# A change to a kernel

A Trainium2 kernel in raw Bass. Each change is traced through the code before it is run; then its result is given, and at the end why.

## The inputs

From the reference program:

~~~python
kernel_name = 'mk_gnn_ffn_d1_gnn_r8_678a8a'
~~~

The reference program's inputs, by name, type and shape:

~~~text
x: float32 [6250, 256]
src: int32 [100000]
dst: int32 [100000]
L0_gnn_w_in: float32 [256, 256]
L0_gnn_b_in: float32 [256]
L0_gnn_ln1_g: float32 [2, 256]
L0_gnn_ln1_b: float32 [2, 256]
L0_gnn_ln2_g: float32 [2, 256]
L0_gnn_ln2_b: float32 [2, 256]
L0_gnn_wq: float32 [2, 256, 256]
L0_gnn_bq: float32 [2, 256]
L0_gnn_wk: float32 [2, 256, 256]
L0_gnn_bk: float32 [2, 256]
L0_gnn_wv: float32 [2, 256, 256]
L0_gnn_bv: float32 [2, 256]
L0_gnn_wo: float32 [2, 256, 256]
L0_gnn_bo: float32 [2, 256]
L0_gnn_w1: float32 [2, 256, 1024]
L0_gnn_b1: float32 [2, 1024]
L0_gnn_w2: float32 [2, 1024, 256]
L0_gnn_b2: float32 [2, 256]
L0_ffn_attention_mask: float32 [8, 1, 1, 512]
L0_ffn_wr: float32 [256, 1]
L0_ffn_br: float32 [1]
L0_ffn_w1: float32 [256, 1024]
L0_ffn_b1: float32 [1024]
L0_ffn_w2: float32 [1024, 256]
L0_ffn_b2: float32 [256]
~~~

## The kernel

This version passes the check below. Parts that the changes do not touch are left out, as marked.

~~~python
from contextlib import ExitStack
import concourse.bass as bass
from concourse import mybir
ALU = mybir.AluOpType
ACT = mybir.ActivationFunctionType
AX = mybir.AxisListType
F32 = mybir.dt.float32
BF16 = mybir.dt.bfloat16
I32 = mybir.dt.int32
P = 128
N, D = 6250, 256
E = 100000
H, DH = 8, 32
FF = 1024
# ... lines 15 to 20 left out
BLOCKS = -(-N // P)
LAST = N - (BLOCKS - 1) * P
G = 8
# ... lines 24 to 26 left out
SC = -(-STEPS // P)
ENDS = 2 * STEPS
ETILES = ENDS // P
assert ENDS % P == 0
MERGES = ETILES + BLOCKS - 1
KV = 2 * D
QC = D + 2 * H
SELW = P + 2
ZM = 40
PAD_DST = 50000
class Phase(ExitStack):
    def __init__(self, nc):
        super().__init__()
        self.nc, self.semaphores = nc, []
# ... lines 41 to 49 left out
class Progress:
    def __init__(self, nc, ctx, name, lanes):
        self.sems = [ctx.semaphore(f"{name}_{i}") for i in range(lanes)]
        self.base = [0] * lanes
        self.steps = ()
    def begin(self, steps):
        self.steps = tuple(steps)
        self.place = {s: i + 1 for i, s in enumerate(self.steps)}
        assert len(self.place) == len(self.steps)
        self.told = [0] * len(self.sems)
    def end(self, turns):
        for i, t in enumerate(turns):
            self.base[i] += t * len(self.steps)
    def at(self, turn, step):
        lane, k, c = turn
        value = self.base[lane] + c * len(self.steps) + self.place[step]
        return value if k is None else k * len(self.steps) + value
    def wait(self, eng, turn, step, beside=None):
        if beside is not None:
            wait_beside(eng, beside, self.sems[turn[0]], self.at(turn, step))
        else:
            eng.wait_ge(self.sems[turn[0]], self.at(turn, step))
    def last_of(self, *steps):
        return max(steps, key=lambda s: self.place[s])
    def wait_turn(self, eng, turn, beside=None):
        lane, k, c = turn
        value = self.base[lane] + c * len(self.steps)
        value = value if k is None else k * len(self.steps) + value
        if beside is not None:
            wait_beside(eng, beside, self.sems[lane], value)
        else:
            eng.wait_ge(self.sems[lane], value)
    def tick(self, ins, turn, step):
        lane = turn[0]
        assert self.steps[self.told[lane] % len(self.steps)] == step, (step, self.steps[self.told[lane] % len(self.steps)])
        self.told[lane] += 1
        ins.then_inc(self.sems[lane], 1)
        return ins
def wait_beside(eng, plain, sem, value):
    if not isinstance(value, int):
        value = eng.to_reg(value)
        eng.wait_ge(plain, 1)
    eng.wait_ge(sem, value)
def bc(ap, shape):
    return ap.broadcast_to(shape)
def plan_steps(nc, src, dst, dram, keep):
    with Phase(nc) as ctx:
        def sb(name, shape, dt=F32):
            return ctx.enter_context(nc.sbuf_tensor("plan_" + name, shape, dt))
        def ps(name, shape, dt=F32):
            return ctx.enter_context(nc.psum_tensor("plan_" + name, shape, dt))
        def sem(name):
            return ctx.semaphore("plan_" + name)
# ... lines 103 to 113 left out
        step = sb("step", [P, SC])
# ... lines 115 to 137 left out
        last = sb("last", [P, SC, P])
# ... lines 139 to 142 left out
        pt = [ps(f"pt{i}", [P, 3, P]) for i in range(2)]
# ... lines 144 to 162 left out
        s_first = sem("first")
# ... lines 164 to 179 left out
        def _(dve):
            def link(ins, name=None):
                ins.then_inc(s_v, 1)
# ... lines 183 to 238 left out
            link(v.tensor_tensor(last[:, :, 0:P - 1], dg[:, :, 0:P - 1], dg[:, :, 1:P], ALU.not_equal), "last")
# ... lines 240 to 242 left out
            for j in range(SC):
                dve.wait_ge(s_turned, j + 1)
                v.tensor_copy(tab_i[:, j * P:(j + 1) * P], pt[j % 2][:, 0, :]).then_inc(s_taken, 1)
                v.tensor_copy(tab_c[:, j * P:(j + 1) * P], pt[j % 2][:, 1, :]).then_inc(s_taken, 1)
                v.tensor_copy(tab_l[:, j * P:(j + 1) * P], pt[j % 2][:, 2, :]).then_inc(s_taken, 1)
# ... lines 248 to 266 left out
        at = count["at"]
        @block.gpsimd
        def _(pool):
# ... lines 270 to 282 left out
            g.indirect_dma_start(eg[:, :], None, dram["ends"][0:ENDS].rearrange("(t p) -> t p", p=P),
                                 bass.IndirectOffsetOnAxis(ap=etile_i[:, 0:1], axis=0)).then_inc(s_egather, 16)
        @block.sync
        def _(sp):
# ... lines 287 to 312 left out
            sp.dma_start(dram["last"], tab_l[:, :]).then_inc(s_store, 16)
# ... lines 314 to 318 left out
        def _(pe):
# ... lines 320 to 323 left out
            pe.wait_ge(s_v, at["last"])
            for j in range(SC):
# ... lines 326 to 329 left out
                t.transpose(pt[j % 2][:, 2, :], last[:, j, :], keep["ident"][:, :]).then_inc(s_turned, 1)
# ... lines 331 to 333 left out
            t.transpose(pe3[:, :], erel[:, :], keep["ident"][:, :]).then_inc(s_eturn, 1)
def constants(nc, keep):
    with Phase(nc) as ctx:
# ... lines 337 to 342 left out
        def _(pool):
            g = nc.gpsimd
            g.memset(keep["ident"][:, :], 0.0).then_inc(s_a, 1)
# ... lines 346 to 354 left out
            nc.vector.tensor_copy(keep["part"][:, :], part_i[:, :])
# ... lines 356 to 359 left out
QBUFS = 2
ABUFS = 4
def later(turn, n):
    lane, k, c = turn
    g = 4 * c + lane + n
    return (g % 4, k, g // 4)
def is_first(turn):
    return turn[1] is None and turn[0] == 0 and turn[2] == 0
def edge_pass(nc, layer, dram, keep):
    with Phase(nc) as ctx:
        def sb(name, shape, dt=F32):
            return ctx.enter_context(nc.sbuf_tensor(f"edge{layer}_{name}", shape, dt))
        def ps(name, shape, dt=F32):
            return ctx.enter_context(nc.psum_tensor(f"edge{layer}_{name}", shape, dt))
        def sem(name):
            return ctx.semaphore(f"edge{layer}_{name}")
        acc, ends, qc = keep["acc"], keep["ends"], keep["qc"]
        kv = sb("kv", [P, 2, G, KV])
# ... lines 378 to 381 left out
        last = sb("last", [P, 4, G])
# ... lines 383 to 400 left out
        s_row = [[sem(f"rows{i}_{j}") for j in range(G)] for i in range(2)]
        dve_p = Progress(nc, ctx, f"edge{layer}_dve", 4)
        act_p = Progress(nc, ctx, f"edge{layer}_act", 4)
        pe_p = Progress(nc, ctx, f"edge{layer}_pe", 4)
        dve_steps = ["spread"]
# ... lines 406 to 413 left out
        def fill(sems, depth, turn):
            lane, k, c = turn
            if depth == 4:
                return sems[lane], (16 * (c + 1) if k is None else k * 16 + 16 * (c + 1))
            n = 2 * c + lane // 2
            return sems[lane % 2], (16 * (n + 1) if k is None else k * 32 + 16 * (n + 1))
# ... lines 420 to 429 left out
        def number(turn, scale):
            lane, k, c = turn
            g = (4 * c + lane) * scale
            return g if k is None else k * (4 * scale) + g
        block = ctx.enter_context(nc.Block())
        @block.sync
        def _(sp):
# ... lines 437 to 443 left out
            def load_rel(turn, wait=True):
                if wait:
                    dve_p.wait(sp, later(turn, -2), "spread", beside=s_clear)
# ... lines 447 to 449 left out
            def load_rest(turn, wait=True):
                if wait:
                    before = later(turn, -4)
                    dve_p.wait(sp, before, f"value{PAIRS - 1}", beside=s_clear)
                    act_p.wait(sp, before, f"ends{G - 1}", beside=s_clear)
                slot = turn[0]
                s = s_table[slot]
                for tab, name in ((col, "col"), (last, "last")):
                    sp.dma_start(tab[:, slot, :], dram[name][:, bass.ds(number(turn, G), G)]).then_inc(s, 16)
# ... lines 459 to 461 left out
            def load_flags(turn, wait=True):
                if wait:
                    dve_p.wait(sp, later(turn, -2), "top", beside=s_clear)
                s = fill(s_flags, 2, turn)[0]
                for w in range(2):
                    rows = dram["flags"][w][bass.ds(number(turn, G), G), :].unsqueeze(1)
                    sp.dma_start(flags[:, turn[0] % 2, w, :], bc(rows, [G, H, P])).then_inc(s, 16)
# ... lines 469 to 493 left out
        def _(pool):
            def rows(turn, first=False):
                lane = turn[0] % 2
                for j in range(G):
                    if j == 0:
                        wait_beside(pool, s_clear, *fill(s_idx, 4, turn))
                    if not first:
                        pe_p.wait(pool, later(turn, -2), f"sums{j}", beside=s_clear)
                    nc.gpsimd.indirect_dma_start(
                        kv[:, lane, j, :], None, dram["kv"],
                        bass.IndirectOffsetOnAxis(ap=idx[:, turn[0], j:j + 1], axis=0)).then_inc(s_row[lane][j], 16)
# ... lines 505 to 512 left out
        def _(dve):
# ... lines 514 to 518 left out
            def spread_of(turn, first=False):
                if not first:
                    pe_p.wait(dve, later(turn, -2), f"q{PAIRS - 1}")
# ... lines 522 to 524 left out
            def table(turn, times=3):
                lane, k, c = turn
                value = 48 * (c + 1)
                dve.wait_ge(s_table[lane], value if k is None else k * 48 + value)
            def body(turn, first=False, end=False):
                before = None if first else later(turn, -1)
                for what, m in WEAVE:
                    lane = turn[0] % 2
                    if what == "product":
                        pe_p.wait(dve, turn, f"q{m}")
# ... lines 535 to 552 left out
            def scan_up(turn):
# ... lines 554 to 556 left out
                dve.wait_ge(s_flags[lane % 2], value if k is None else k * 64 + value)
                pe_p.wait(dve, turn, "score_t")
                dve_p.tick(v.tensor_tensor_scan(up[:, :], flags[:, lane % 2, 0, :], pst, -BIG, ALU.add, ALU.max),
                           turn, "up")
            def rest(turn, what, m, earliest=False):
# ... lines 562 to 566 left out
                elif what == "weigh":
                    table(turn)
                    pe_p.wait(dve, turn, "max_t")
# ... lines 570 to 573 left out
                elif what == "tail":
                    if not earliest:
                        pe_p.wait(dve, later(turn, -1), f"sums{2 * m + 1}")
# ... lines 577 to 580 left out
                    if m == 0:
                        act_p.wait(dve, turn, "weights")
# ... lines 583 to 592 left out
        def _(pe):
            t = nc.tensor
            pe.wait_ge(s_clear, 1 + ABUFS)
            def q_at(turn, m):
                if m == 0:
                    lane, k, c = turn
                    value = 48 * (c + 1)
                    wait_beside(pe, s_clear, s_table[lane], value if k is None else k * 48 + value)
# ... lines 601 to 603 left out
            def spread_q(turn, m, at, first=False):
# ... lines 605 to 608 left out
                elif not first:
                    dve_p.wait(pe, later(turn, -1), f"product{m + PAIRS - QBUFS}")
                for j in (2 * m, 2 * m + 1):
                    mm = t.matmul(psq[m % QBUFS][:, j % 2, :], spread[:, turn[0] % 2, j * P:(j + 1) * P],
                                  qc[:, bass.ds(at[j % 2], D)], start=True, stop=True)
                pe_p.tick(mm, turn, f"q{m}")
            def body(turn, first=False, end=False):
                for what, m in WEAVE:
# ... lines 617 to 625 left out
                    elif what == "turn":
                        dve_p.wait(pe, turn, f"score{PAIRS - 1}", beside=s_clear)
# ... lines 628 to 630 left out
            def rest(turn, what, m, earliest=False):
                lane = turn[0] % 2
                if what == "top":
                    dve_p.wait(pe, turn, "top", beside=s_clear)
                    pe_p.tick(t.transpose(psm, top[:, :], keep["ident"][0:G * H, 0:G * H]), turn, "max_t")
                elif what == "tail":
                    dve_p.wait(pe, turn, f"value{m}")
                    for j in (2 * m, 2 * m + 1):
                        if j >= ABUFS:
                            act_p.wait(pe, turn, f"ends{j - ABUFS}")
                        elif not earliest:
                            act_p.wait(pe, later(turn, -1), f"ends{j + G - ABUFS}")
# ... lines 643 to 656 left out
        def _(act):
# ... lines 658 to 662 left out
            def rest(turn, what, m, places, earliest=False):
                lane = turn[0] % 2
                if what == "top":
                    lane_, k, c = turn
                    value = 48 * (c + 1)
                    wait_beside(act, s_clear, s_table[lane_], value if k is None else k * 48 + value)
# ... lines 669 to 673 left out
                elif what == "tail":
                    if m + 1 < PAIRS:
                        places[m + 1] = columns_at(turn, m + 1)
                    for j in (2 * m, 2 * m + 1):
                        at = places[m][j % 2]
                        if j > 0 or not earliest:
                            act_p.wait(act, turn if j else later(turn, -1), f"acc{(j - 1) % G}")
                        pe_p.wait(act, turn, f"sums{j}")
# ... lines 682 to 694 left out
def merge_ends(nc, layer, dram, keep):
    with Phase(nc) as ctx:
        def sb(name, shape, dt=F32):
            return ctx.enter_context(nc.sbuf_tensor(f"merge{layer}_{name}", shape, dt))
        def ps(name, shape, dt=F32):
            return ctx.enter_context(nc.psum_tensor(f"merge{layer}_{name}", shape, dt))
        def sem(name):
            return ctx.semaphore(f"merge{layer}_{name}")
        ends, qc, ident = keep["ends"], keep["qc"], keep["ident"]
# ... lines 704 to 709 left out
        part = sb("part", [P, 2, QC - D + H])
        rows = sb("rows", [P, ETILES * QC])
        one_hot = sb("one_hot", [P, 2, P])
        eregs = sb("eregs", [1, P, 2], I32)
        pt = [ps(f"t{i}", [P, 512]) for i in range(2)]
# ... lines 715 to 720 left out
        dve_p = Progress(nc, ctx, f"merge{layer}_dvep", 2)
        pe_p = Progress(nc, ctx, f"merge{layer}_pep", 2)
# ... lines 723 to 732 left out
        def number(turn):
            lane, k, c = turn
            return 2 * c + lane if k is None else k * 2 + (2 * c + lane)
# ... lines 736 to 741 left out
        def _(dve):
            v = nc.vector
            def link(ins, name=None):
                ins.then_inc(s_v, 1)
# ... lines 746 to 778 left out
            def body(turn):
                lane = turn[0]
                pe_p.wait_turn(dve, turn)
# ... lines 782 to 785 left out
                pe_p.wait(dve, turn, "summed")
# ... lines 787 to 792 left out
        at = count["at"]
# ... lines 794 to 798 left out
        def _(pe):
# ... lines 800 to 802 left out
            for u in range(ETILES):
# ... lines 804 to 806 left out
                t.transpose(pt[u % 2][:, 0:P], ends[:, 0, cut], ident[:, :])
                t.transpose(pt[u % 2][:, P:D], ends[:, 1, cut], ident[:, :])
                for i, row in enumerate((ends[0:H, 2, cut], closing[:, cut], up[:, cut])):
                    mm = t.transpose(pt[u % 2][:, D + i * H:D + (i + 1) * H], row, ident[0:H, 0:H])
                mm.then_inc(s_turned, 1)
            pe.wait_ge(s_v, at[f"row{ETILES - 1}"])
            pe.wait_ge(s_regs, 16)
            def body(turn):
                lane = turn[0]
                at_ = pe.value_load(eregs[0:1, bass.ds(number(turn), 1), 0:1], min_val=0, max_val=(ETILES - 1) * QC)
                dve_p.wait(pe, turn, "one_hot")
                pe_p.tick(t.matmul(pm[lane][:, :], one_hot[:, lane, :], rows[:, bass.ds(at_, QC)],
                                   start=True, stop=True), turn, "summed")
            pairs_of(pe, body)
# ... lines 821 to 838 stand in the diff
        def sb(name, shape, dt=F32):
            return ctx.enter_context(nc.sbuf_tensor(f"{kind}_{name}", shape, dt))
        def ps(name, shape, dt=F32):
            return ctx.enter_context(nc.psum_tensor(f"{kind}_{name}", shape, dt))
        def sem(name):
            return ctx.semaphore(f"{kind}_{name}")
        acc, qc, ident, self_ = keep["acc"], keep["qc"], keep["ident"], keep["self"]
        x = sb("x", [P, 2, D])
        h = sb("h", [P, 2, D])
        xn = sb("xn", [P, 2, D])
        xt = sb("xt", [P, 2, D])
        st = sb("st", [P, 2, 6])
        mv = sb("mv", [P, 2, 2])
        var = sb("var", [P, 2, 1])
        minus_half = sb("minus_half", [P, 2, 1])
        half_bits = sb("half_bits", [P, 2, 1], I32)
        yy = sb("yy", [P, 2, 1])
# ... lines 856 to 861 stand in the diff
            n = vec.shape[0] // P
            t = sb(name, [P, n])
            loads.append((t[:, :], vec.rearrange("(c p) -> p c", p=P)))
            return t
        def row_of(name, vec, into=None):
            n = vec.shape[0]
            t = sb(name, [P, n]) if into is None else into
            loads.append((t[:, 0:n] if into is None else into, vec.partition_broadcast(P)))
            return t
        def mat_of(name, mat, into=None):
            c = mat.shape[0] // P
            t = sb(name, [P, c, mat.shape[1]])[:, :, :] if into is None else into
# ... lines 874 to 878 left out
        if kind != "last":
# ... lines 880 to 886 left out
            kv_out = sb("kv_out", [P, 2, KV])
        if kind != "first":
# ... lines 889 to 892 left out
            w_2 = mat_of("w_2", a["L0_gnn_w2"][layer])
# ... lines 894 to 898 left out
            ab = sb("ab", [P, 2, 3, P])
            agg = sb("agg", [P, 2, D])
            zm = sb("zm", [P, 2, 2 * H])
# ... lines 902 to 906 left out
            z2 = sb("z2", [P, 2, H])
            has = sb("has", [P, 2, H])
            hid = sb("hid", [P, 2, FF])
        if kind == "last":
            f_1 = mat_of("f_1", a["L0_ffn_w1"])
            f_b1 = col_of("f_b1", a["L0_ffn_b1"])
            f_2 = mat_of("f_2", a["L0_ffn_w2"])
            f_b2 = row_of("f_b2", a["L0_ffn_b2"])
# ... lines 915 to 920 stand in the diff
        s_h = [sem(f"h{i}") for i in range(2)]
        s_v = [sem(f"v{i}") for i in range(2)]
        s_hout = [sem(f"h_out{i}") for i in range(2)]
        s_kvout = [sem(f"kv_out{i}") for i in range(2)]
        def norm_steps(tag):
            return [f"{tag}_{s}" for s in
                    ["stats", "moments", "var", "minus_half", "bits", "guess"] +
                    [f"{x}{n}" for n in range(NEWTON) for x in ("square", "newton")] + ["normed"]]
        dve_steps = {
            "norm_in": norm_steps("in"), "project_in": ["h"], "norm_q": norm_steps("q"),
            "qkv_out": ["kv", "q", "qk", "self"],
            "sums_in": ["h_b", "agg", "zm", "top", "has", "below_m", "below_s"],
            "merge": ["z_scaled", "e_has", "z_sum", "z_inv", "by", "agg_scaled", "v_scaled", "merged"],
            "attended": ["attended"],
            "norm_ff": norm_steps("ff") + ["h_b2"] + (["h_x"] if kind == "last" else []),
            "ffn_out": ["ffn"], "norm_out": norm_steps("out"),
# ... lines 937 to 977 stand in the diff
            b = (2 * c + lane) * scale
            return b if k is None else k * (2 * scale) + b
        def landed(eng, sems, turn, beside=None):
            lane, k, c = turn
            value = 16 * (c + 1) if k is None else k * 16 + 16 * (c + 1)
            if beside is None:
                eng.wait_ge(sems[lane], value)
            else:
                wait_beside(eng, beside, sems[lane], value)
        def stored_before(eng, sems, turn):
            lane, k, c = turn
            if k is not None or c > 0:
                eng.wait_ge(sems[lane], 16 * c if k is None else k * 16 + 16 * c)
        block = ctx.enter_context(nc.Block())
        @block.sync
        def _(sp):
            def load(turn, first=False, rows=P):
                lane = turn[0]
                before = later(turn, -2)
                at = bass.ds(number(turn, P), rows)
                full = bass.ds(number(turn, P), P)
                if kind != "middle":
                    if not first:
                        dve_p.wait(sp, before, "in_normed" if kind == "first" else "h_x", beside=s_zero)
                    sp.dma_start(x[0:rows, lane, :], a["x"][at, :]).then_inc(s_x[lane], 16)
                if kind != "first":
                    if not first:
# ... lines 1005 to 1032 stand in the diff
                    landed(sp, s, (0, None, BLOCKS // 2))
                    landed(sp, s, (1, None, BLOCKS // 2 - 1))
        @block.gpsimd
        def _(pool):
            with nc.allow_non_contiguous_dma(reason="biases and gains as columns"):
                for tile_, source in loads:
                    pool.dma_start(tile_, source).then_inc(s_weights, 16)
        @block.vector
        def _(dve):
            v = nc.vector
            def step(ins, turn, name):
                dve_p.tick(ins, turn, name)
                dve_p.wait(dve, turn, name)
            def norm(turn, rows, tag):
                i = turn[0]
                dve_p.tick(v.bn_stats(out=st[:, i, :], in_=rows), turn, f"{tag}_stats")
                dve_p.wait(dve, turn, f"{tag}_stats", beside=s_weights)
# ... lines 1050 to 1057 left out
                for n in range(NEWTON):
                    step(v.scalar_tensor_tensor(out=yy[:, i, :], in0=rs[:, i, :], scalar=minus_half[:, i, 0:1],
                                                in1=rs[:, i, :], op0=ALU.mult, op1=ALU.mult),
                         turn, f"{tag}_square{n}")
                    step(v.scalar_tensor_tensor(out=rs[:, i, :], in0=yy[:, i, :], scalar=1.5, in1=rs[:, i, :],
                                                op0=ALU.add, op1=ALU.mult), turn, f"{tag}_newton{n}")
                step(v.tensor_scalar(xn[:, i, :], rows, mv[:, i, 0:1], rs[:, i, 0:1], ALU.subtract, ALU.mult),
                     turn, f"{tag}_normed")
            def heads(ap):
                return ap.rearrange("p (h d) -> p h d", h=H)
            def per_head(ap):
                return bc(ap.unsqueeze(2), [P, H, DH])
            def do(turn, stage):
                i = turn[0]
                xi, hi, prod = x[:, i, :], h[:, i, :], pt[i][:, D:2 * D]
                if stage == "norm_in":
                    landed(dve, s_x, turn)
                    norm(turn, xi, "in")
                elif stage == "project_in":
                    stored_before(dve, s_hout, turn)
                    pe_p.wait(dve, turn, "in_p")
                    step(v.tensor_tensor(hi, prod, b_in[:, :], ALU.add), turn, "h")
                elif stage == "norm_q":
                    norm(turn, hi, "q")
                elif stage == "qkv_out":
                    pe_p.wait(dve, turn, "qkv")
                    stored_before(dve, s_kvout, turn)
                    q = qc[:, bass.ds(number(turn, QC), D)]
                    dve_p.tick(v.tensor_tensor(kv_out[:, i, :], ph[i][:, D:3 * D], b_qkv[:, D:3 * D], ALU.add),
                               turn, "kv")
                    step(v.tensor_tensor(q, ph[i][:, 0:D], b_qkv[:, 0:D], ALU.add), turn, "q")
                    dve_p.tick(v.tensor_tensor(tmp[:, i, :], q, kv_out[:, i, 0:D], ALU.mult), turn, "qk")
                    dve_p.wait(dve, turn, "qk", beside=s_weights)
                    step(v.tensor_reduce(self_[:, bass.ds(number(turn, H), H)], heads(tmp[:, i, :]), AX.X, ALU.add),
                         turn, "self")
                elif stage == "sums_in":
                    landed(dve, s_h, turn)
                    if kind == "middle":
                        stored_before(dve, s_hout, turn)
                    dve_p.tick(v.tensor_tensor(hi, h_in[:, i, :], b_o[:, :], ALU.add), turn, "h_b")
                    pe_p.wait(dve, turn, "acc_t")
# ... lines 1099 to 1108 stand in the diff
                    step(v.tensor_scalar(has[:, i, :], z, 0.5, None, ALU.is_ge), turn, "has")
                    dve_p.tick(v.tensor_tensor(dd[:, i, 0:H], m, mx[:, i, :], ALU.subtract), turn, "below_m")
                    dve_p.tick(v.tensor_tensor(dd[:, i, H:2 * H], own, mx[:, i, :], ALU.subtract), turn, "below_s")
                elif stage == "merge":
                    def both(ap):
                        return ap.rearrange("p (c h) -> p c h", c=2)
                    z, m = zm[:, i, 0:H], zm[:, i, H:2 * H]
                    act_p.wait(dve, turn, "exp")
                    dve_p.tick(v.tensor_tensor(zz[:, i, :], z, ee[:, i, 0:H], ALU.mult), turn, "z_scaled")
                    step(v.tensor_tensor(both(eh[:, i, :]), both(ee[:, i, :]), bc(has[:, i, :].unsqueeze(1), [P, 2, H]),
                                         ALU.mult), turn, "e_has")
                    step(v.tensor_tensor(z2[:, i, :], zz[:, i, :], ee[:, i, H:2 * H], ALU.add), turn, "z_sum")
                    step(v.reciprocal(zz[:, i, :], z2[:, i, :]), turn, "z_inv")
                    step(v.tensor_tensor(both(zm[:, i, :]), both(eh[:, i, :]), bc(zz[:, i, :].unsqueeze(1), [P, 2, H]),
# ... lines 1123 to 1129 left out
                elif stage == "attended":
                    pe_p.wait(dve, turn, "attend")
                    step(v.tensor_tensor(hi, hi, prod, ALU.add), turn, "attended")
                elif stage == "norm_ff":
                    norm(turn, hi, "ff")
                    step(v.tensor_tensor(hi, hi, b_2[:, :], ALU.add), turn, "h_b2")
                    if kind == "last":
                        landed(dve, s_x, turn)
                        dve_p.tick(v.tensor_tensor(hi, hi, xi, ALU.add), turn, "h_x")
                elif stage == "ffn_out":
                    pe_p.wait(dve, turn, "ffn_2")
                    if kind == "last":
                        dve_p.wait(dve, turn, "h_x")
                        step(v.tensor_tensor(tmp[:, i, :], hi, prod, ALU.add), turn, "ffn")
                    else:
                        step(v.tensor_tensor(hi, hi, prod, ALU.add), turn, "ffn")
# ... lines 1146 to 1164 stand in the diff
            blocks_of(dve, do)
        @block.tensor
        def _(pe):
            t = nc.tensor
            def turn_rows(turn, rows, name):
                for half in range(2):
                    mm = t.transpose(pt[turn[0]][:, half * P:(half + 1) * P], rows[:, half * P:(half + 1) * P],
                                     ident[:, :])
                pe_p.tick(mm, turn, name)
            def project(turn, w, name):
                for half in range(2):
                    mm = t.matmul(pt[turn[0]][:, D:2 * D], xt[:, turn[0], half * P:(half + 1) * P], w[:, half, :],
                                  start=(half == 0), stop=(half == 1))
                pe_p.tick(mm, turn, name)
            def hidden(turn, w, name):
                i = turn[0]
                for c in range(FF // P):
                    for half in range(2):
                        mm = t.matmul(ph[i][:, c * P:(c + 1) * P], w[:, half, c * P:(c + 1) * P],
# ... lines 1184 to 1194 stand in the diff
                i = turn[0]
                if stage in ("norm_in", "norm_q", "norm_ff", "norm_out"):
# ... lines 1197 to 1203 stand in the diff
                    act_p.wait(pe, turn, "q_x")
                    for at, n in ((0, 512), (512, D)):
                        for half in range(2):
# ... lines 1207 to 1218 stand in the diff
                elif stage == "attend":
                    act_p.wait(pe, turn, "agg_x")
                    project(turn, w_o, "attend")
                elif stage == "ffn_1":
# ... lines 1223 to 1234 stand in the diff
        def _(act):
            s = nc.scalar
            def do(turn, stage):
                i = turn[0]
                if stage in ("norm_in", "norm_out", "turn_agg"):
                    tag = {"norm_in": "in", "norm_out": "out", "turn_agg": "agg"}[stage]
                    pe_p.wait(act, turn, f"{tag}_t")
                    act_p.tick(s.copy(xt[:, i, :], pt[i][:, 0:D]), turn, f"{tag}_x")
                elif stage in ("norm_q", "norm_ff"):
                    tag, g, b = ("q", g1, b1n) if stage == "norm_q" else ("ff", g2, b2n)
                    pe_p.wait(act, turn, f"{tag}_t")
                    for half in range(2):
                        cut = slice(half * P, (half + 1) * P)
# ... lines 1248 to 1256 stand in the diff
                    name, func, bias = (("gelu", ACT.Gelu, b_1) if stage == "ffn_1" else
                                        ("gelu_out", ACT.Gelu_apprx_tanh, f_b1))
                    for c in range(FF // P):
                        if c % BANK == 0:
                            pe_p.wait(act, turn, f"{stage}_{c // BANK}")
                        cut = slice(c * P, (c + 1) * P)
                        act_p.tick(s.activation(hid[:, i, cut], ph[i][:, cut], func, bias=bias[:, c:c + 1]),
                                   turn, f"{name}{c}")
            act.wait_ge(s_weights, 16 * len(loads))
            blocks_of(act, do)
def select_and_store(nc, dram, keep, out):
    with Phase(nc) as ctx:
        def sb(name, shape, dt=F32):
            return ctx.enter_context(nc.sbuf_tensor(f"final_{name}", shape, dt))
        def sem(name):
            return ctx.semaphore(f"final_{name}")
        acc, qc, gates = keep["acc"], keep["qc"], keep["gates"]
# ... lines 1274 to 1279 left out
        part = sb("part", [P, 1])
        ones = sb("ones", [P, P])
        before = sb("before", [P, P])
# ... lines 1283 to 1295 left out
        rows = sb("rows", [P, 7, D])
# ... lines 1297 to 1299 left out
        prior = ctx.enter_context(nc.psum_tensor("final_prior", [P, BLOCKS], F32))
# ... lines 1301 to 1304 left out
        s_prior = sem("prior")
# ... lines 1306 to 1308 left out
        SPAN = 7
# ... lines 1310 to 1320 left out
        def _(dve):
            v = nc.vector
            def link(ins, name=None):
                ins.then_inc(s_v, 1)
# ... lines 1325 to 1380 left out
        at = count["at"]
        @block.tensor
        def _(pe):
            t = nc.tensor
            for i, n in enumerate(need):
# ... lines 1386 to 1391 left out
                t.matmul(total[:, :], ones[:, :], part[:, :], start=True, stop=True).then_inc(s_total, 1)
        @block.sync
        def _(sp):
            for n in range(BLOCKS // SPAN):
                sp.wait_ge(s_v, at[f"rows{n}"])
                r = rows if n % 2 == 0 else rows2
                first = n * SPAN * P
# ... lines 1399 to 1401 left out
                else:
# ... lines 1403 to 1405 left out
                    sp.dma_start(out[first + whole:N, :], r[0:LAST, SPAN - 1, :]).then_inc(s_out[n % 2], 16)
            sp.wait_ge(s_out[0], 16 * 5)
            sp.wait_ge(s_out[1], 16 * 3)
def build(nc, a, out):
    with ExitStack() as ctx:
        def sb(name, shape, dt=F32):
            return ctx.enter_context(nc.sbuf_tensor(name, shape, dt))
        def dr(name, shape, dt=F32):
            return nc.dram_tensor(name, shape, dt).ap()
        keep = {"ident": sb("ident", [P, P]), "cols": sb("cols", [P, SELW]), "part": sb("part", [P, 1]),
                "ecol": sb("ecol", [P, P]), "self": sb("self", [P, BLOCKS * H]), "gates": sb("gates", [P, BLOCKS])}
        dram = {"src": dr("src_padded", (TILES * P,), I32), "dst": dr("dst_padded", (TILES * P,), I32),
                "ends": dr("step_ends", (SC * P * 2,)), "regs": dr("step_regs", (SC * P, 2), I32),
                "rel": dr("step_rel", (SC * P, P), BF16), "flags": dr("step_flags", (2, SC * P, P)),
                "idx": dr("step_src", (P, SC * P), I32), "col": dr("step_col", (P, SC * P)),
                "last": dr("step_last", (P, SC * P)), "eregs": dr("end_regs", (P, 2), I32),
                "h": dr("h", (BLOCKS * P, D)), "kv": dr("kv", (BLOCKS * P, KV))}
        constants(nc, keep)
        plan_steps(nc, a["src"], a["dst"], dram, keep)
        keep["qc"] = sb("qc", [P, BLOCKS * QC])
        keep["acc"] = sb("acc", [P, 3, (BLOCKS + 1) * P])
        clear_sums(nc, keep)
        node_pass(nc, "first", a, dram, keep)
        for layer in range(LAYERS):
            with nc.sbuf_tensor(f"ends{layer}", [P, 3, ENDS], F32) as ends:
# ... lines 1431 to 1455 left out
~~~

## The check

Each version is built for the chip and then run in the instruction-level simulator with its race detector on. The run must end, and the outputs must be finite and agree with the reference within bounds. A version can fail by a data race, a semaphore race, a deadlock, NaN or inf, wrong values, a read of memory that it has not written, or a refusal by the build. The simulator fills memory that was never written with NaN and refuses most reads of bytes that still belong to an earlier tile. The race detector takes semaphore waits and drains, with what follows from them, as order. Queue order serves between TensorE's matmuls and transposes, except in the row-tile case below; on another engine it does not order a compute instruction's write after an earlier compute instruction's read, whatever the distance. It also counts as data races, when nothing orders them, two engines on one PSUM bank and 32-partition quadrant, reads included; two matmuls from different row tiles of one tiling mode into one bank and quadrant; and two Pool instructions in which different Q7 cores both read or both write the same 16 partitions, the cores being counted from each operand's start partition. A wait on an engine's compute instruction covers its earlier compute instructions. Most reads of SBUF or PSUM bytes last written under another tensor's name are refused, padding included.

## Change 1, to the kernel above

~~~diff
--- before.py
+++ after.py
@@ -821,18 +821,32 @@
 RSQRT_GUESS = 0x5F3759DF
 NEWTON = 3
 BANK = 4
+ROLES = {"next": 1, "new": 0, "old": -1, "older": -2}
 WEAVES = {
-    "first": (("old", "norm_q"), ("old", "qkv"), ("new", "norm_in"), ("old", "qkv_out"), ("new", "project_in")),
-    "middle": (("new", "sums_in"), ("old", "ffn_2"), ("new", "merge"), ("old", "ffn_out"), ("new", "turn_agg"),
-               ("new", "attend"), ("old", "norm_q"), ("new", "attended"), ("old", "qkv"), ("new", "norm_ff"),
-               ("new", "ffn_1"), ("old", "qkv_out")),
-    "last": (("new", "sums_in"), ("old", "ffn_2"), ("new", "merge"), ("old", "ffn_out"), ("new", "turn_agg"),
-             ("new", "attend"), ("old", "norm_out"), ("new", "attended"), ("old", "out_1"), ("new", "norm_ff"),
-             ("old", "gate"), ("old", "out_2"), ("old", "y_out"), ("new", "ffn_1")),
+    "first": (("older", "qkv"), ("new", "norm_in"), ("new", "project"), ("older", "qkv_out"),
+              ("old", "project_in"), ("old", "norm_q")),
+    "middle": (("new", "sums_in"), ("new", "merge"), ("older", "qkv"), ("older", "qkv_out"), ("new", "turn_agg"),
+               ("new", "attend"), ("old", "ffn_2"), ("new", "attended"), ("new", "norm_ff"), ("next", "sums_t"),
+               ("new", "ffn_1"), ("old", "ffn_out"), ("old", "norm_q")),
+    "last": (("new", "sums_in"), ("new", "merge"), ("older", "out_1"), ("older", "gate"), ("new", "turn_agg"),
+             ("new", "attend"), ("older", "out_2"), ("old", "ffn_2"), ("new", "attended"), ("new", "norm_ff"),
+             ("older", "y_out"), ("next", "sums_t"), ("new", "ffn_1"), ("old", "ffn_out"), ("old", "norm_out")),
 }
+class RoleProgress:
+    def __init__(self, nc, ctx, name, weave, steps):
+        self.of = {}
+        for role in ROLES:
+            mine = [s for which, stage in weave if which == role for s in steps.get(stage, ())]
+            if mine:
+                progress = Progress(nc, ctx, f"{name}_{role}", 2)
+                progress.begin(mine)
+                self.of.update({s: progress for s in mine})
+    def wait(self, eng, turn, step, beside=None):
+        self.of[step].wait(eng, turn, step, beside)
+    def tick(self, ins, turn, step):
+        return self.of[step].tick(ins, turn, step)
 def node_pass(nc, kind, a, dram, keep):
     weave = WEAVES[kind]
-    stages = [stage for part in ("new", "old") for which, stage in weave if which == part]
     layer = 0 if kind != "last" else 1
     nxt = 0 if kind == "first" else 1
     with Phase(nc) as ctx:
@@ -856,6 +870,7 @@
         rs = sb("rs", [P, 2, 1])
         tmp = sb("tmp", [P, 2, D])
         pt = [ps(f"pt{i}", [P, 512]) for i in range(2)]
+        sums = [ps(f"sums{i}", [P, 512]) for i in range(2)]
         ph = [ps(f"ph{i}", [P, 1024]) for i in range(2)]
         loads = []
         def col_of(name, vec):
@@ -915,6 +930,7 @@
             w_r = row_of("w_r", a["L0_ffn_wr"].rearrange("d o -> (d o)"))
             b_r = row_of("b_r", a["L0_ffn_br"])
             gate = sb("gate", [P, 2, 1])
+            scratch = sb("scratch", [P, D])
         s_weights = sem("weights")
         s_zero = sem("zero")
         s_x = [sem(f"x{i}") for i in range(2)]
@@ -937,41 +953,38 @@
             "gate": ["weighed", "base", "gate0", "gate", "gate_kept"], "y_out": ["y_b", "y"],
         }
         pe_steps = {
-            "norm_in": ["in_t"], "project_in": ["in_p"], "norm_q": ["q_t"], "qkv": ["qkv"],
-            "sums_in": ["acc_t"], "turn_agg": ["agg_t"], "attend": ["attend"], "norm_ff": ["ff_t"],
+            "norm_in": ["in_t"], "project": ["in_p"], "norm_q": ["q_t"], "qkv": ["qkv"],
+            "sums_t": ["acc_t"], "turn_agg": ["agg_t"], "attend": ["attend"], "norm_ff": ["ff_t"],
             "ffn_1": ["ffn_1_0", "ffn_1_1"], "ffn_2": ["ffn_2"],
             "norm_out": ["out_t"], "out_1": ["out_1_0", "out_1_1"], "out_2": ["out_2"],
         }
         act_steps = {
             "norm_in": ["in_x"], "norm_q": ["q_x0", "q_x"],
-            "sums_in": ["acc", "exp"], "turn_agg": ["agg_x"], "norm_ff": ["ff_x0", "ff_x"],
+            "sums_t": ["acc"], "sums_in": ["exp"], "turn_agg": ["agg_x"], "norm_ff": ["ff_x0", "ff_x"],
             "ffn_1": [f"gelu{i}" for i in range(FF // P)], "norm_out": ["out_x"],
             "out_1": [f"gelu_out{i}" for i in range(FF // P)],
         }
-        progress = {}
-        for name, steps in (("dve", dve_steps), ("pe", pe_steps), ("act", act_steps)):
-            progress[name] = Progress(nc, ctx, f"{kind}_{name}", 2)
-            progress[name].begin([s for stage in stages for s in steps.get(stage, ())])
-        dve_p, pe_p, act_p = progress["dve"], progress["pe"], progress["act"]
+        dve_p = RoleProgress(nc, ctx, f"{kind}_dve", weave, dve_steps)
+        pe_p = RoleProgress(nc, ctx, f"{kind}_pe", weave, pe_steps)
+        act_p = RoleProgress(nc, ctx, f"{kind}_act", weave, act_steps)
         def later(turn, n):
             lane, k, c = turn
             b = 2 * c + lane + n
             return (b % 2, k, b // 2)
-        def woven(do, new, old):
-            for which, stage in weave:
-                turn = new if which == "new" else old
-                if turn is not None:
-                    do(turn, stage)
+        def exists(turn):
+            return turn[1] is not None or 0 <= 2 * turn[2] + turn[0] < BLOCKS
+        def woven(do, turn):
+            for role, stage in weave:
+                if exists(later(turn, ROLES[role])):
+                    do(later(turn, ROLES[role]), stage)
         def blocks_of(eng, do):
-            woven(do, (0, None, 0), None)
-            for b in range(1, 4):
-                woven(do, later((0, None, 0), b), later((0, None, 0), b - 1))
+            for b in range(-1, 4):
+                woven(do, later((0, None, 0), b))
             with eng.Fori(2, BLOCKS // 2) as k:
                 for lane in range(2):
-                    woven(do, (lane, k, 0), later((lane, k, 0), -1))
-            final = (0, None, BLOCKS // 2)
-            woven(do, final, later(final, -1))
-            woven(do, None, final)
+                    woven(do, (lane, k, 0))
+            for b in range(BLOCKS - 1, BLOCKS + 2):
+                woven(do, later((0, None, 0), b))
         assert BLOCKS % 2 == 1
         def number(turn, scale=1):
             lane, k, c = turn
@@ -1005,28 +1018,30 @@
                         dve_p.wait(sp, before, "merged", beside=s_zero)
                     sp.dma_start(h_in[:, lane, :], dram["h"][full, :]).then_inc(s_h[lane], 16)
                     sp.dma_start(v_in[:, lane, :], dram["kv"][full, D:KV]).then_inc(s_v[lane], 16)
-            def store(turn):
+            def store_h(turn):
                 lane = turn[0]
-                at = bass.ds(number(turn, P), P)
-                if kind == "last":
-                    return
                 dve_p.wait(sp, turn, "h" if kind == "first" else "ffn", beside=s_zero)
-                sp.dma_start(dram["h"][at, :], h[:, lane, :]).then_inc(s_hout[lane], 16)
+                sp.dma_start(dram["h"][bass.ds(number(turn, P), P), :], h[:, lane, :]).then_inc(s_hout[lane], 16)
+            def store_kv(turn):
+                lane = turn[0]
                 dve_p.wait(sp, turn, "kv", beside=s_zero)
-                sp.dma_start(dram["kv"][at, :], kv_out[:, lane, :]).then_inc(s_kvout[lane], 16)
+                sp.dma_start(dram["kv"][bass.ds(number(turn, P), P), :], kv_out[:, lane, :])\
+                    .then_inc(s_kvout[lane], 16)
             def one(turn, b=None):
-                if b is None or b + 1 < BLOCKS:
-                    load(later(turn, 1), first=b == 0, rows=LAST if b == BLOCKS - 2 else P)
-                if b is None or b > 0:
-                    store(later(turn, -1))
+                if exists(later(turn, 1)):
+                    load(later(turn, 1), first=b is not None and b < 1, rows=LAST if b == BLOCKS - 2 else P)
+                if kind != "last":
+                    if exists(later(turn, -1)):
+                        store_h(later(turn, -1))
+                    if exists(later(turn, -2)):
+                        store_kv(later(turn, -2))
             sp.wait_ge(s_zero, 1)
-            load((0, None, 0), first=True)
-            for b in range(4):
+            for b in range(-1, 4):
                 one(later((0, None, 0), b), b)
             with sp.Fori(2, BLOCKS // 2 - 1) as k:
                 for lane in range(2):
                     one((lane, k, 0))
-            for b in range(BLOCKS - 3, BLOCKS + 1):
+            for b in range(BLOCKS - 3, BLOCKS + 2):
                 one(later((0, None, 0), b), b)
             if kind != "last":
                 for s in (s_hout, s_kvout):
@@ -1099,10 +1114,10 @@
                     z, m = zm[:, i, 0:H], zm[:, i, H:2 * H]
                     own = self_[:, bass.ds(number(turn, H), H)]
                     at = number(turn, QC)
-                    dve_p.tick(v.tensor_tensor(agg[:, i, :], pt[i][:, 0:D], qc[:, bass.ds(at, D)], ALU.add),
+                    dve_p.tick(v.tensor_tensor(agg[:, i, :], sums[i][:, 0:D], qc[:, bass.ds(at, D)], ALU.add),
                                turn, "agg")
                     step(v.tensor_tensor(zm[:, i, :].rearrange("p (c h) -> p c h", c=2),
-                                         pt[i][:, D:D + 64].rearrange("p (c n) -> p c n", c=2)[:, :, 0:H],
+                                         sums[i][:, D:D + 64].rearrange("p (c n) -> p c n", c=2)[:, :, 0:H],
                                          qc[:, bass.ds(at + D, 2 * H)].rearrange("p (c h) -> p c h", c=2), ALU.add),
                          turn, "zm")
                     dve_p.tick(v.tensor_tensor(mx[:, i, :], own, m, ALU.max), turn, "top")
@@ -1146,19 +1161,19 @@
                 elif stage == "norm_out":
                     norm(turn, tmp[:, i, :], "out")
                 elif stage == "gate":
-                    dve_p.tick(v.tensor_tensor(agg[:, i, :], xn[:, i, :], w_r[:, :], ALU.mult), turn, "weighed")
+                    dve_p.tick(v.tensor_tensor(scratch[:, :], xn[:, i, :], w_r[:, :], ALU.mult), turn, "weighed")
                     dve_p.tick(v.tensor_tensor(qc[:, bass.ds(number(turn, QC), D)], tmp[:, i, :], xn[:, i, :],
                                                ALU.add), turn, "base")
                     dve_p.wait(dve, turn, "weighed")
-                    step(v.tensor_reduce(gate[:, i, :], agg[:, i, :], AX.X, ALU.add), turn, "gate0")
+                    step(v.tensor_reduce(gate[:, i, :], scratch[:, :], AX.X, ALU.add), turn, "gate0")
                     step(v.tensor_tensor(gate[:, i, :], gate[:, i, :], b_r[:, :], ALU.add), turn, "gate")
                     dve_p.tick(v.tensor_copy(keep["gates"][:, bass.ds(number(turn), 1)], gate[:, i, :]),
                                turn, "gate_kept")
                 elif stage == "y_out":
                     pe_p.wait(dve, turn, "out_2")
-                    step(v.tensor_tensor(agg[:, i, :], prod, f_b2[:, :], ALU.add), turn, "y_b")
+                    step(v.tensor_tensor(scratch[:, :], sums[i][:, 0:D], f_b2[:, :], ALU.add), turn, "y_b")
                     step(v.tensor_scalar(acc[:, 0:2, bass.ds(number(turn, P), P)],
-                                         agg[:, i, :].rearrange("p (c n) -> p c n", c=2), gate[:, i, 0:1], None,
+                                         scratch[:, :].rearrange("p (c n) -> p c n", c=2), gate[:, i, 0:1], None,
                                          ALU.mult), turn, "y")
             v.memset(x[:, :, :], 0.0).then_inc(s_zero, 1)
             dve.wait_ge(s_weights, 16 * len(loads))
@@ -1184,11 +1199,10 @@
                                       xt[:, i, half * P:(half + 1) * P], start=(half == 0), stop=(half == 1))
                     if c % BANK == BANK - 1:
                         pe_p.tick(mm, turn, f"{name}_{c // BANK}")
-            def output(turn, w, name, gelu):
-                i = turn[0]
+            def output(turn, w, name, gelu, out):
                 for c in range(FF // P):
                     act_p.wait(pe, turn, f"{gelu}{c}")
-                    mm = t.matmul(pt[i][:, D:2 * D], hid[:, i, c * P:(c + 1) * P], w[:, c, :],
+                    mm = t.matmul(out, hid[:, turn[0], c * P:(c + 1) * P], w[:, c, :],
                                   start=(c == 0), stop=(c == FF // P - 1))
                 pe_p.tick(mm, turn, name)
             def do(turn, stage):
@@ -1197,7 +1211,7 @@
                     tag = stage[5:]
                     dve_p.wait(pe, turn, f"{tag}_normed")
                     turn_rows(turn, xn[:, i, :], f"{tag}_t")
-                elif stage == "project_in":
+                elif stage == "project":
                     act_p.wait(pe, turn, "in_x")
                     project(turn, w_in, "in_p")
                 elif stage == "qkv":
@@ -1207,12 +1221,15 @@
                             mm = t.matmul(ph[i][:, at:at + n], xt[:, i, half * P:(half + 1) * P],
                                           w_qkv[:, half, at:at + n], start=(half == 0), stop=(half == 1))
                     pe_p.tick(mm, turn, "qkv")
-                elif stage == "sums_in":
+                elif stage == "sums_t":
                     act_p.wait(pe, turn, "acc", beside=s_weights)
-                    dve_p.wait_turn(pe, turn, beside=s_weights)
+                    if exists(later(turn, -2)):
+                        dve_p.wait(pe, later(turn, -2), "zm", beside=s_weights)
+                    if kind == "last" and exists(later(turn, -4)):
+                        dve_p.wait(pe, later(turn, -4), "y_b", beside=s_weights)
                     for half in range(2):
-                        t.transpose(pt[i][:, half * P:(half + 1) * P], ab[:, i, half, :], ident[:, :])
-                    pe_p.tick(t.transpose(pt[i][:, D:D + ZM], ab[0:ZM, i, 2, :], ident[0:ZM, 0:ZM]), turn, "acc_t")
+                        t.transpose(sums[i][:, half * P:(half + 1) * P], ab[:, i, half, :], ident[:, :])
+                    pe_p.tick(t.transpose(sums[i][:, D:D + ZM], ab[0:ZM, i, 2, :], ident[0:ZM, 0:ZM]), turn, "acc_t")
                 elif stage == "turn_agg":
                     dve_p.wait(pe, turn, "merged")
                     turn_rows(turn, agg[:, i, :], "agg_t")
@@ -1223,12 +1240,14 @@
                     act_p.wait(pe, turn, "ff_x")
                     hidden(turn, w_1, "ffn_1")
                 elif stage == "ffn_2":
-                    output(turn, w_2, "ffn_2", "gelu")
+                    output(turn, w_2, "ffn_2", "gelu", pt[i][:, D:2 * D])
                 elif stage == "out_1":
                     act_p.wait(pe, turn, "out_x")
                     hidden(turn, f_1, "out_1")
                 elif stage == "out_2":
-                    output(turn, f_2, "out_2", "gelu_out")
+                    if exists(later(turn, 2)):
+                        dve_p.wait(pe, later(turn, 2), "zm")
+                    output(turn, f_2, "out_2", "gelu_out", sums[i][:, 0:D])
             pe.wait_ge(s_weights, 16 * len(loads))
             blocks_of(pe, do)
         @block.scalar
@@ -1248,9 +1267,11 @@
                         act_p.tick(s.activation(xt[:, i, cut], pt[i][:, cut], ACT.Identity,
                                                 bias=b[:, half:half + 1], scale=g[:, half:half + 1]),
                                    turn, f"{tag}_x" if half else f"{tag}_x0")
+                elif stage == "sums_t":
+                    if exists(later(turn, -2)):
+                        pe_p.wait(act, later(turn, -2), "acc_t")
+                    act_p.tick(s.copy(ab[:, i, :, :], acc[:, :, bass.ds(number(turn, P), P)]), turn, "acc")
                 elif stage == "sums_in":
-                    pe_p.wait_turn(act, turn)
-                    act_p.tick(s.copy(ab[:, i, :, :], acc[:, :, bass.ds(number(turn, P), P)]), turn, "acc")
                     dve_p.wait(act, turn, "below_s")
                     act_p.tick(s.activation(ee[:, i, :], dd[:, i, :], ACT.Exp, scale=SCALE), turn, "exp")
                 elif stage in ("ffn_1", "out_1"):
~~~

### Trace

1. The hunks in order.
 - `ROLES`, new `WEAVES`, `RoleProgress`: one `Progress` (two semaphores) per engine and role. Blocks now span up to four roles.
 - `sums = [ps(f"sums{i}", [P, 512]) ...]`: two new PSUM tensors.
 - `scratch`, [P, 256] fp32, in the last pass only.
 - Step tables: `project` split from `project_in` on PE, `sums_t` split from `sums_in` on PE and ACT. `exists`, `woven` and `blocks_of` rewritten with turns -1..3, a loop over k = 2..23, then 48..50.
 - SP: `store` becomes `store_h` (one block back) and `store_kv` (two back); trips start at -1 and end at 50.
 - DVE: `agg` and `zm` read `sums[i]`; the gate and `y_out` use `scratch` and `sums[i]`.
 - PE: `output` takes its target, `sums_t` writes `sums[i]` behind waits on `zm` and `y_b`, and `out_2` writes `sums[i][:, 0:D]` behind `zm`.
 - ACT: the `acc` copy moves to `sums_t`, behind `acc_t` of two blocks earlier.

2. PSUM space. `pt` is 2 x 2048 bytes, `sums` 2 x 2048, `ph` 2 x 4096: 16384 bytes per partition. The Trainium skill's PSUM page gives 16 KiB in 8 banks, so this fits exactly. `scratch` adds 1 KiB of SBUF in one pass; the full total cannot be formed from the printed lines.

3. Turns and semaphore values. BLOCKS = 49. Turn -1 is `(1, None, -1)`; only its `next`, block 0, exists. Turns 0..3 run what exists. The loop covers b = 4..47, with `next` up to 48 and `older` down to 2. Turn 48 has no `next`, turn 49 has old 48 and older 47, turn 50 has older 48. Each role therefore ticks its steps once per block in order. A lane's `at` value is `(b//2)*len + place`; in the loop, (0,k,-1) gives `k*len - len + place`, which matches. The `told` assertion is met because `mine` follows the weave order.

4. SP trips. Turn -1 loads block 0 and turn 0 loads block 1, both with `first`. The loop k = 2..22 covers 4..45, then 46..50. b = 47 loads 48 with LAST rows. `store_h` ends at 48 in turn 49, and `store_kv` at 48 in turn 50. The final waits match 25 and 24 stores. In turn b, `store_h(b-1)` and `store_kv(b-2)` wait for DVE steps that DVE reaches in turn b, so SP closes no cycle.

5. `sums` banks. Can `acc_t(b+1)` overwrite values that DVE has not read? PE waits `zm` of b-1, which also covers the earlier `agg`. In the last pass, `out_2(b-2)` waits `zm(b)` before reusing `sums[b%2]`, DVE reads it at `y_b`, and `acc_t(b+2)` waits `y_b(b-2)`. ACT copies `ab` behind `acc_t` of two blocks earlier. All closed, collisions included.

6. Middle pass, `ph`, `pt` and `xt`. `qkv(b-2)` writes `ph[b%2]` after `ffn_2(b-2)` has waited for every gelu in turn b-1. `ffn_1(b)` follows `ff_x(b)`, which follows `ff_normed(b)`, after DVE's `qkv_out(b-2)`. `agg_t(b)` writes `pt[b%2]` after `merged(b)`, behind DVE's `ffn_out(b-2)`, and after PE's `qkv(b-2)` waited `q_x`. `agg_x(b)` overwrites `xt[b%2]` behind `agg_t(b)`, which PE issues after `qkv(b-2)`. Closed.

7. Middle and last, `xn`. `norm_q(b-1)` fills `xn[(b-1)%2]` at the end of turn b. The next write there is `ff_normed(b+1)`; before it DVE passes `qkv_out(b-1)` with `pe_p.wait(dve, turn, "qkv")`, and PE's `qkv(b-1)` follows `q_t(b-1)`. In the last pass the `attend(b+1)` wait covers `out_t(b-1)`. Closed.

8. First pass, `xn`. The weave ends with `("old", "norm_q")` and each turn's DVE work begins with `("new", "norm_in")`. DVE in turn 1: `norm_in(1)`, `project_in(0)`, `norm_q(0)`. In turn 2: `norm_in(2)`, `qkv_out(0)`, `project_in(1)`, `norm_q(1)`. Blocks 0 and 2 share lane 0. So `q_normed(0)` writes `xn[:, 0, :]`, and the next write on DVE to those bytes is `in_normed(2)`, through the same line `step(v.tensor_scalar(xn[:, i, :], rows, ...))`. In between PE must read them: `turn_rows(turn, xn[:, i, :], f"{tag}_t")` for `q_t(0)`, at the end of its turn 1. Is there a wait on PE between the two DVE writes?

9. DVE's waits there: `landed(dve, s_x, turn)` for block 2, then its own `dve_p` steps inside `norm`. The first PE wait in turn 2 is `pe_p.wait(dve, turn, "qkv")` in `qkv_out(0)`. That would cover `q_t(0)`, but it comes after `norm_in(2)`. The last earlier PE wait is `in_p(0)` in `project_in(0)`; PE ticked that in turn 0, before `q_t(0)`. Lines 1050 to 1057 in the body of `norm` are left out; the steps between `stats` and the first Newton trip are DVE arithmetic by their names, and the verdict rests on the printed waits.

10. Could the x load carry the order? `load(2)` waits `in_normed` of block 0 and is issued in SP's trip 1. Before it SP has waited at most for earlier DVE steps, none after `q_t(0)`. In the loop, the load of b comes after `store_h(b-3)` and `store_kv(b-4)`. `kv(b-4)` follows `qkv(b-4)` on PE, which is older than `q_t(b-2)`. No route.

11. Did the old weave order it? It had `("old", "norm_q"), ("old", "qkv"), ("new", "norm_in"), ("old", "qkv_out")`: DVE waited for `qkv(b-2)` in turn b-1, before `norm_in(b)` in turn b. Deferring `qkv` by one turn and moving `norm_q` to the end took that wait out of the gap. The new order thus leaves a PE read and a DVE write of `xn[:, 0, :]` unordered, for block 2 and every later block.

12. Remaining accesses of the first pass. `in_x(b)` overwrites `xt[b%2]` behind `in_t(b)`, which PE issues after `qkv(b-2)`. `in_t(b)` writes `pt[b%2]` after PE waited `q_x(b-2)`, whose DVE predecessor `q_normed(b-2)` follows DVE's read in `project_in(b-2)`. `h` is guarded by `stored_before(dve, s_hout, turn)`. These close; only `xn` stays open.

13. Deadlock and legality. DVE, PE and ACT follow the same weave, and each of their waits on one another names a stage earlier in it, one in a previous turn, or the same stage, where the waits run one way. ACT `exp(b)` needs `below_s(b)`, which needs `acc_t(b)` from turn b-1. In the last pass, `out_2(b-2)` waits `zm(b)`, reached by DVE at that turn's start. No cycle. `sums` operands are read by DVE with one PSUM input each and written by PE, and `acc_t` writes the columns `zm` reads (D to D+7 and D+32 to D+39, inside ZM = 40).

14. Weighing. The values may well come out right, since the long Newton chain delays the second write. The detector needs order, not luck: `in_normed(2)` overwrites `xn[:, 0, :]` with nothing ordering it after `q_t(0)`. This is in the first node pass, before the middle and last passes run, and it does not depend on data. The forecast is a data race on `xn` between VectorE and TensorE; only a wait hidden in the left-out lines of `norm`, on PE or by way of another engine, would prevent it.

Verdict before the run: it fails with a data race (chance of passing: 7 in 100).

### Result

The version failed with a data race.

~~~text
RaceCondition: Single-core race (core 0)
WRITE(first_xn) without proper synchronization with prior op READ(first_xn) which is PE instruction #34, but this WRITE is only synchronized with PE instructions through #29.
Prior Instruction I-1145 :  PE Matmult wait:S[first_dve_old_0]>=14 out=[dt.float32@first_pt0_set:[[512, 128], [1, 128]]] in=[dt.float32@ident_set:[[128, 128], [1, 128]], dt.float32@first_xn_set:[[512, 128], [1, 128]]] start_tensor_calc=True stop_tensor_calc=True is_transpose=True tile_size=(128, 128) tile_position=(0, 0) 
Current Instruction I-658 : DVE TensorScalarPtr wait:S[first_dve_new_0]>=25 out=[dt.float32@first_xn_set:[[512, 128], [1, 256]]] in=[dt.float32@first_x_set:[[512, 128], [1, 256]], dt.float32@first_mv_set:[[4, 128], [1, 1]], dt.float32@first_rs_set:[[2, 128], [1, 1]]] op0=AluOpType.subtract reverse0=False op1=AluOpType.mult reverse1=False apply_transpose=False is_tensor_scalar_addr=False is_scalar_tensor_tensor=False is_tensor_tensor_scan=False negate_second_output=False  update:S[first_dve_new_0]++1
~~~

## Trying a fix

Steps 8 to 11 found this. `S[first_dve_old_0]>=14` is `q_normed` of block 0; `S[first_dve_new_0]>=25` is 13 steps plus 12, before block 2's `in_normed`. PE #29 is `in_p(0)`; five matmuls later, #34 starts `q_t(0)`. A wait for `q_t` two blocks back must precede `norm_in`.

~~~diff
--- before.py
+++ after.py
@@ -1088,4 +1088,6 @@
                 if stage == "norm_in":
                     landed(dve, s_x, turn)
+                    if exists(later(turn, -2)):
+                        pe_p.wait(dve, later(turn, -2), "q_t")
                     norm(turn, xi, "in")
                 elif stage == "project_in":
~~~

PE issues `q_t(b-2)` at the end of turn b-1, after DVE's `q_normed(b-2)` of that turn, so DVE can wait for it at the start of turn b without a cycle. In the loop the count is one block per lane back, positive from k = 2. Both transposes are covered by the tick. No buffer is added. The middle and last passes were never reached; their printed buffers close when retraced, but left-out lines and register use remain a risk. Chance of passing: 85 in 100.

The patched version passed the check.

The run confirms the cause and shows no second fault; the patched version was not run on a chip. The wait cures the race. "must precede `norm_in`" is too strong: only the `in_normed` write needs it. Placed at the stage's start, it also holds the statistics and Newton steps of `norm_in(b)` behind `q_t(b-2)`, an overlap given up. The new weave stays whole.

## Why change 1 failed

The deciding rule is the check's: order between engines comes from semaphore waits and drains, with what follows from them, and time spent in a chain of steps is not order. Before the change, DVE's wait for `qkv` of block b-2 came in turn b-1, ahead of `in_normed(b)`, and it covered the earlier `q_t(b-2)`, so `xn` needed no wait of its own.

On a chip the engines synchronize only through semaphores, and the Trainium skill calls unsynchronized access to the same memory a real hazard. A late PE could transpose block 2's rows; how often is not run.

The trace in hindsight. Steps 8 to 11 decided it, and they hold but for one detail: step 11 names `xn[:, 0, :]` for every later block, while the odd blocks from block 3 on race on `xn[:, 1, :]`. Recounted, step 2's PSUM total of 4096 + 4096 + 8192 = 16384 bytes, step 3's loop blocks 4 to 47 and step 4's stores, 25 and 24, agree.

Step 9 left the omitted lines of `norm` open; the message settles that no wait stands there that covers the read. That the middle and last passes close, as steps 5 to 7 and 13 argued, is borne out by the patched version, in the simulator only.

To carry over. When stages of a software pipeline are reordered or deferred, list for each reused buffer the last accesses before its next write, and find the wait, direct or by way of another engine, that orders that write after each of them. A wait that used to cover the read may now come after the write.
